# A change to a kernel

A Trainium2 kernel in raw Bass. Each change is traced through the code before it is run; then its result is given, and at the end why.

## The inputs

From the reference program:

~~~python
kernel_name = 'mk_gnn_preln_d1_gnn_r8_cac31f'
_drawn_inputs = setup_inputs
def setup_inputs(seed: int=0):
    np.random.seed(seed)
    _w = jnp.asarray
    def _rec_inputs():
        import jax
        import jax.numpy as jnp
        _gk = jax.random.key(seed)
        x = -0.0003713 + 1 * jax.random.normal(jax.random.fold_in(_gk, 1), (6250, 128), jnp.float32)
        _s = jax.random.randint(jax.random.fold_in(_gk, 2), (50000,), 0, 6250, jnp.int32)
        _d = jax.random.randint(jax.random.fold_in(_gk, 3), (50000,), 0, 6250, jnp.int32)
        _loop = jnp.arange(6250, dtype=jnp.int32)
        src = jnp.concatenate([_s, _d, _loop])
        dst = jnp.concatenate([_d, _s, _loop])
        _o = jnp.argsort(dst, stable=True)
        src = src[_o]
        dst = dst[_o]
        edge_type_8 = jax.random.randint(jax.random.fold_in(_gk, 12), (106250,), 0, 8, jnp.int32)
        return (x, src, dst, edge_type_8)
    x, src, dst, edge_type_8 = _rec_inputs()
    def _L0_gnn_setup():
        import jax, jax.numpy as jnp
        import numpy as np
        N_NODES = 12500
        N_EDGES = 75000
        DIM = 128
        NUM_RELS = 8
        key = jax.random.key(seed)
        k_x, k_ei, k_et, k_w, k_root = jax.random.split(key, 5)
        x = jax.random.normal(k_x, (N_NODES, DIM), dtype=jnp.float32)
        edge_index = jax.random.randint(k_ei, (2, N_EDGES), 0, N_NODES, dtype=jnp.int64)
        edge_type = jax.random.randint(k_et, (N_EDGES,), 0, NUM_RELS, dtype=jnp.int64)
        W = jax.random.normal(k_w, (NUM_RELS, DIM, DIM), dtype=jnp.float32) * 0.05
        W_root = jax.random.normal(k_root, (DIM, DIM), dtype=jnp.float32) * 0.05
        bias = jnp.zeros((DIM,), dtype=jnp.float32)
        return {'x': x, 'W': W, 'W_root': W_root, 'bias': bias, 'edge_index': edge_index, 'edge_type': edge_type}
    _L0_gnn_all = _L0_gnn_setup()
    _L0_gnn_in = {k: v for k, v in _L0_gnn_all.items() if k in ('W', 'W_root', 'bias')}
    del _L0_gnn_all
    return {'x': x, 'src': src, 'dst': dst, 'edge_type_8': edge_type_8, 'L0_gnn_W': _L0_gnn_in['W'], 'L0_gnn_W_root': _L0_gnn_in['W_root'], 'L0_gnn_bias': _L0_gnn_in['bias']}
def setup_inputs(seed=0):
    import zlib
    import numpy as np
    out = dict(_drawn_inputs(seed))
    spreads = {'L0_gnn_bias': (0.0, 0.1)}
    factors = {}
    for name, (base, spread) in spreads.items():
        noise = np.random.default_rng([zlib.crc32(name.encode()), seed]).standard_normal(out[name].shape)
        drawn = base * np.exp(spread * noise) if base else spread * noise
        out[name] = jnp.asarray(drawn.astype(out[name].dtype))
    for name, factor in factors.items():
        out[name] = (out[name] * factor).astype(out[name].dtype)
    return out
~~~

## The kernel

This version passes the check below. Parts that the changes do not touch are left out, as marked.

~~~python
from contextlib import ExitStack
from math import ceil, floor, sqrt
import numpy as np
import concourse.bass as bass
from concourse import mybir
P = 128
F = 128
R = 8
N = 6250
E = 106250
WHOLE = 48
SPARE = 5
RAW = P + SPARE
TILES = WHOLE + ceil((E - WHOLE * P) / RAW)
GT = 3
GROUPS = 5
IT = GT * GROUPS
BLK = 116
ITERS = ceil(TILES / IT)
BLOCKS = ceil(N / BLK)
LAG = 2
GALL = ceil(TILES / GT)
ENDG = (ITERS - 1) * GROUPS
TAILB = range(BLOCKS - LAG - 2, BLOCKS)
ENDB = TAILB[0]
ENDI = ITERS - 2
EARLY = ENDI * GROUPS
# ... lines 28 to 36 left out
RING = 5
LIVE = 4
SEG = BLK * R
RC = 126
RG = RC // GT
CHUNKS = ceil(TILES / RC)
# ... lines 43 to 56 left out
WINDOWS = [window(j) for j in range(GT)]
WINN = WINDOWS[-1][1]
WIN = WINN * R
OHW = max(b - a for a, b in WINDOWS) * R
SPAN = RING * BLK
TRASH = ceil(BLOCKS * SEG / P) * P
INV_STEPS = 3
# ... lines 64 to 69 left out
ZERO_CUTS = (0, 200, LIVE * BLK, SPAN + WINN)
# ... lines 71 to 74 left out
LOOPS = 16
SLOTS = 32
ABOVE = 4096.0
LOOP_FLAG = 1024.0
# ... lines 79 to 88 left out
def rgcn(nc, x, src, dst, etype, w, w_root, bias, out):
# ... lines 90 to 93 left out
    with ExitStack() as ctx:
        def sb(name, shape, dt=f32):
            return ctx.enter_context(nc.sbuf_tensor(name, shape, dt))
        def pb(name, shape, dt=f32):
            return ctx.enter_context(nc.psum_tensor(name, shape, dt))
        def sem(name):
            return ctx.enter_context(nc.semaphore(name))
        x_all = sb("x_all", [P, BLOCKS, F])
# ... lines 102 to 132 left out
        top = sb("top", [RC, CHUNKS, SLOTS])
        words_i = sb("words_i", [P, 2 * RC], i32)
        key_i = sb("key_i", [P, 2 * RC], i32)
# ... lines 136 to 143 stand in the diff
        onehot = sb("onehot", [P, IT, OHW])
        loophot = sb("loophot", [GT * SLOTS, GROUPS, WIN], bf16)
        loop_far = sb("loop_far", [GT * SLOTS, WIN])
        ring = sb("ring", [P, 2, R, SPAN + WINN])
        blk = sb("blk", [P, R, BLK])
# ... lines 149 to 152 left out
        h_own = sb("h_own", [P, F])
        hT = sb("hT", [P, BLK])
        tail_hT = sb("tail_hT", [P, len(TAILB), BLK])
# ... lines 156 to 162 stand in the diff
        ident = sb("ident", [P, P])
        ones = sb("ones", [P, P])
        ones_bf = sb("ones_bf", [P, P], bf16)
        flags_bf = sb("flags_bf", [GT * SLOTS, P], bf16)
        iota = sb("iota", [P, WIN])
        zeros = sb("zeros", [P, SEG])
# ... lines 169 to 176 stand in the diff
        row_bad = sb("row_bad", [RC, 4, CHUNKS])
        row_ok = sb("row_ok", [RC, CHUNKS])
        row_gap = sb("row_gap", [RC, 4, CHUNKS])
# ... lines 180 to 201 left out
        acc = pb("acc", [P, GROUPS, 2, 256])
        fin = pb("fin", [P, 2, 512])
        zp = pb("zp", [P, 512])
# ... lines 205 to 211 stand in the diff
        pads, ident_made, iota_made, laps_made, low_made, rows_made = (
            sem("pads"), sem("ident_made"), sem("iota_made"), sem("laps_made"), sem("low_made"), sem("rows_made"))
        eps_made, ones_made, zeros_made, ring_cleared, top_made = (
            sem("eps_made"), sem("ones_made"), sem("zeros_made"), sem("ring_cleared"), sem("top_made"))
        table_loaded = sem("table_loaded")
        stats_done, aggr_done, std_ready, rstd_done, norm_ready = (
            sem("stats_done"), sem("aggr_done"), sem("std_ready"), sem("rstd_done"), sem("norm_ready"))
        h_ready, h_stored = sem("h_ready"), sem("h_stored")
# ... lines 220 to 224 left out
        src0_i, base_ready, minus_base_ready = sem("src0_i"), sem("base_ready"), sem("minus_base_ready")
        laps_ready, at_ready, near_step = sem("laps_ready"), sem("at_ready"), sem("near_step")
# ... lines 227 to 231 left out
        onehot_ready, loop_far_ready, loophot_ready = sem("onehot_ready"), sem("loop_far_ready"), sem("loophot_ready")
        gathered = [sem(f"gathered{j}") for j in range(2 * IT)]
        group_summed, group_added = sem("group_summed"), sem("group_added")
        passed = sem("passed")
        fold_done, summed, slot_clear = sem("fold_done"), sem("summed"), sem("slot_clear")
        own_T, own_sb, own_part_made, blk_made = sem("own_T"), sem("own_sb"), sem("own_part_made"), sem("blk_made")
        cnt_T, cnt_sb, inv_step = sem("cnt_T"), sem("cnt_sb"), sem("inv_step")
        z_low, z_root, z_high = sem("z_low"), sem("z_root"), sem("z_high")
        term_added, y_ready, stored = sem("term_added"), sem("y_ready"), sem("stored")
# ... lines 241 to 246 stand in the diff
        g_idx_ready, g_gathered, g_keys, g_spread = sem("g_idx_ready"), sem("g_gathered"), sem("g_keys"), sem("g_spread")
        g_eq_ready, g_summed, g_put_ready, g_put_written = (
            sem("g_eq_ready"), sem("g_summed"), sem("g_put_ready"), sem("g_put_written"))
        g_in, g_sums_in, g_means, g_T = sem("g_in"), sem("g_sums_in"), sem("g_means"), sem("g_T")
        g_own, g_own_T, g_own_sb, g_means_sb, g_z, g_y, g_stored = (
            sem("g_own"), sem("g_own_T"), sem("g_own_sb"), sem("g_means_sb"), sem("g_z"), sem("g_y"), sem("g_stored"))
# ... lines 253 to 272 left out
        def terms_before(b):
            return (ADDS - 1) * b
# ... lines 275 to 284 left out
        leadT = acc_flat[0:RC, 1024:1024 + CHUNKS]
        baseT = acc_flat[:, 2048:2048 + CHUNKS * RG]
        fin_flat = fin[:, :, :].rearrange("p a w -> p (a w)")
        lapsT = fin_flat[0:1, 0:GALL]
        src0T = zp[:, 0:WHOLE]
        wordsT = acc_flat[:, 1536:1536 + 2 * RC]
        loopsT = acc_flat[0:GT * SLOTS, 0:2 * RG]
# ... lines 292 to 298 stand in the diff
            def rows_of(v, t, rows, chunks, w, step=RAW):
                ap = [[step, rows], [1, w]] if chunks is None else [[step, rows], [RC * step, chunks], [1, w]]
                return bass.AP(v.tensor, start_of(t), ap)
            def chunks(a, v):
# ... lines 303 to 305 left out
                sp.dma_start(e_rows_i[:, a, 1:CHUNKS - 1, 0:w], rows_of(v, RC, RC, CHUNKS - 2, w)).then_inc(done, 16)
# ... lines 307 to 387 left out
        def _(pool):
            nc.gpsimd.memset(ident[:, :], 0.0).then_inc(ident_made, 1)
            pool.wait_ge(ident_made, 1)
            nc.gpsimd.affine_select(out=ident[:, :], in_=ident[:, :], compare_op=ALU.not_equal, fill=1.0,
                                    base=0, pattern=[[-1, P]], channel_multiplier=1).then_inc(ident_made, 1)
            for a, v in ((0, 0), (1, PAD_DST), (2, PAD_TYPE)):
                nc.gpsimd.memset(e_rows_i[:, a, CHUNKS - 1, :], v).then_inc(pads, 1)
            nc.gpsimd.memset(x_all[:, LC, :], 0.0).then_inc(pads, 1)
            for nodes in (x_all, h_all):
                nc.gpsimd.memset(nodes[:, BLOCKS - 1, :], 0.0).then_inc(pads, 1)
            nc.gpsimd.iota(iota[:, :], [[1, WIN]], base=0, channel_multiplier=0,
                           allow_small_or_imprecise_dtypes=True).then_inc(iota_made, 1)
            nc.gpsimd.iota(laps_at[:, :], [[1, 1]], base=SPAN, channel_multiplier=SPAN,
# ... lines 401 to 409 stand in the diff
            pool.wait_ge(src0_i, 1)
# ... lines 411 to 426 left out
            with pool.If(general):
                nc.gpsimd.memset(g_low[:, :], 1.0).then_inc(g_const, 1)
                pool.wait_ge(g_const, 1)
                nc.gpsimd.affine_select(out=g_low[:, :], in_=g_low[:, :], compare_op=ALU.is_gt, fill=0.0,
                                        base=0, pattern=[[-1, P]], channel_multiplier=1).then_inc(g_const, 1)
# ... lines 432 to 434 left out
                with pool.Fori(0, RAW_TILES) as t:
# ... lines 436 to 442 left out
                    nc.gpsimd.indirect_dma_start(
                        out=sums, out_offset=bass.IndirectOffsetOnAxis(ap=g_put[:, :], axis=0),
                        in_=g_v[:, :], in_offset=None, compute_op=ALU.add).then_inc(g_added, 16)
        @block.scalar
        def _(act):
# ... lines 448 to 453 stand in the diff
                nc.scalar.activation(std[:, at], mv[:, at, 1], ACT.Sqrt, bias=eps[:, :]).then_inc(std_ready, 1)
            def tile_deviations(q):
                at = slice(q * GT, (q + 1) * GT)
                act.wait_ge(t_aggr_done, q + 1)
                nc.scalar.activation(t_std[:, at], t_mv[:, at, 1], ACT.Sqrt, bias=eps[:, :]).then_inc(t_std_ready, 1)
            def typed_offsets(c):
                nc.scalar.activation(e_rows[:, 2, c, 0:RAW], e_rows_i[:, 2, c, 0:RAW], ACT.Identity,
                                     bias=minus_base[:, c:c + 1], scale=float(WINN)).then_inc(type_conv, 1)
            deviations(0)
            for k in range(NORM_STEPS):
# ... lines 464 to 471 left out
                act.wait_ge(norm_ready, k + 1)
# ... lines 473 to 484 stand in the diff
                c0, n = PARTS[part]
# ... lines 486 to 496 left out
            def tile_h(q):
                act.wait_ge(t_norm_ready, q + 1)
                for t in range(q * GT, (q + 1) * GT):
                    nc.scalar.activation(hg[:, slot_of(t), :], hg[:, slot_of(t), :], ACT.Relu, bias=t_nmr[:, t:t + 1],
                                         scale=t_rstd[:, t:t + 1]).then_inc(t_h_ready, 1)
# ... lines 502 to 536 left out
            def iteration(i):
                b = block_of(i, LAG)
                slot = ring_slot(b) if b is not None else None
                for q in range(GROUPS):
# ... lines 541 to 554 left out
                    if b is not None:
                        if q == 3:
                            own_to_sbuf(b)
                        if q == 4:
                            counts_to_sbuf(b)
                            clear(b, slot, 1)
                            clear(b, slot, 0)
                    if part_at(i, q, 3, 2) is not None:
                        words_to_sbuf(part_at(i, q, 3, 2))
                    if static(i, STATICS - 2) and q == 2:
                        act.wait_ge(tail_T, 1)
                        nc.scalar.activation(tail_hT[:, :, :].rearrange("p b n -> p (b n)"), tailT,
# ... lines 567 to 579 stand in the diff
            act.wait_ge(flag_ready, 1)
            general = act.value_load(flag[0:1, 0:1], min_val=0, max_val=1)
            with act.If(general):
                def block_h(b, n):
# ... lines 584 to 592 left out
                    for r in range(R):
                        at = (r % (R // 2)) * BLK
                        nc.scalar.activation(blk[:, r, 0:n], fin[:, r // (R // 2), at:at + n], ACT.Copy).then_inc(g_means_sb, 1)
                block_h(0, BLK)
                with act.Fori(1, BLOCKS - 1) as b:
                    block_h(b, BLK)
                block_h(BLOCKS - 1, LASTN)
        @block.vector
# ... lines 601 to 607 stand in the diff
            nc.vector.tensor_copy(src_i[:, 0:WHOLE], src0T).then_inc(src0_i, 1)
            def moments(k):
                dve.wait_ge(x_in[k], 16 * (len(REST_CUTS) if k == NORM_STEPS - 1 else 1))
                for c in range(NORM_CUTS[k], NORM_CUTS[k + 1]):
                    last = nc.vector.bn_stats(stats[:, c, :], x_all[:, c, :])
                last.then_inc(stats_done, 1)
# ... lines 614 to 616 left out
                for c in range(NORM_CUTS[k], NORM_CUTS[k + 1]):
                    last = nc.vector.bn_aggr(mv[:, c, :], stats[:, c, :])
# ... lines 619 to 626 left out
            def tile_moments(q):
                for t in range(q * GT, (q + 1) * GT):
                    dve.wait_ge(gathered[t], 16)
                    last = nc.vector.bn_stats(t_stats[:, t, :], hg[:, slot_of(t), :])
                last.then_inc(t_stats_done, 1)
                dve.wait_ge(t_stats_done, q + 1)
                for t in range(q * GT, (q + 1) * GT):
                    last = nc.vector.bn_aggr(t_mv[:, t, :], t_stats[:, t, :])
# ... lines 635 to 651 left out
            def first_ranks():
                dve.wait_ge(rows_made, 1)
                nc.vector.tensor_scalar(off1[:, :], row_at[:, :], WHOLE - 0.5, 1000.0, ALU.is_lt, ALU.mult).then_inc(off_step, 1)
                nc.vector.tensor_scalar(off2[:, :], row_at[:, :], TILES - 1.5, 1000.0, ALU.is_gt, ALU.mult).then_inc(off_step, 1)
                dve.wait_ge(off_step, 2)
                nc.vector.scalar_tensor_tensor(out=off[:, :], in0=off1[:, :], scalar=1.0, in1=off2[:, :],
                                               op0=ALU.add, op1=ALU.add).then_inc(off_step, 1)
                dve.wait_ge(off_step, 3)
                nc.vector.tensor_tensor(rank_from[:, :], dst_of[:, :, 0], off[:, :], ALU.subtract).then_inc(off_step, 1)
                dve.wait_ge(off_step, 4)
# ... lines 662 to 668 stand in the diff
                return instruction.then_inc(prep_step, 1)
            def prep_done():
# ... lines 671 to 700 left out
            def spare_into_hole(part, k):
# ... lines 702 to 706 left out
                last = nc.vector.tensor_tensor(words[:, 0:n, 0:P], words[:, 0:n, 0:P], fill[:, k % 2, 0:n, :], ALU.add)
# ... lines 708 to 790 left out
            dve.wait_ge(key_ready, 1)
            dve.wait_ge(loop_key_ready, 1)
# ... lines 793 to 809 stand in the diff
                    rows, cols = slice(p0 // GROUPS, (p1 - 1) // GROUPS + 1), slice(p0 % GROUPS, (p1 - 1) % GROUPS + 1)
                    span = lambda v: v.rearrange("p (i q) -> p i q", q=cols.stop - cols.start)
                    last = nc.vector.scalar_tensor_tensor(out=at_i[:, rows, cols], in0=span(lapsT[:, p0 - 2:p1 - 2]),
                                                          scalar=-float(SPAN), in1=span(near[0:1, p0 - 2:p1 - 2]),
# ... lines 814 to 820 stand in the diff
                dve.load(at, at_i[0:1, bass.ds(i, 1), q0:q1].rearrange("p a q -> p (a q)"))
                return q0 * [None] + [dve.snap(reg, donate=True, min_val=0, max_val=SPAN - 1) for reg in at]
            def onehots(i, q, n, between):
                g = i * GROUPS + q
                if isinstance(g, int) and g in PART_GROUPS:
                    dve.wait_ge(key_ready, PART_GROUPS.index(g) + 1)
                    dve.wait_ge(loop_key_ready, PART_GROUPS.index(g) + 1)
                for j in range(n):
                    t = q * GT + j
                    a, e = WINDOWS[j]
                    nc.vector.tensor_scalar(onehot[:, t, 0:(e - a) * R].rearrange("p (r n) -> p r n", r=R), by_node[:, :, a:e],
                                            key_f[:, bass.ds(i * IT + t, 1)], None,
                                            ALU.is_equal).then_inc(onehot_ready, 1)
                    if between:
                        between.pop(0)()
            def add_group(g, q, place, cleared_slots=None):
                at = bass.ds(place, WINN)
                if cleared_slots is not None:
                    dve.wait_ge(slot_clear, cleared_slots)
                if not static(g):
                    dve.wait_ge(group_added, g)
                dve.wait_ge(group_summed, g + 1)
                nc.vector.tensor_tensor(ring[:, :, :, at], ring[:, :, :, at],
                                        acc[:, q, :, :].rearrange("p a (r n) -> p a r n", r=R),
                                        ALU.add).then_inc(group_added, 1)
# ... lines 846 to 862 left out
            def make_block(b):
                slot = bass.ds((b % RING) * BLK, BLK)
                dve.wait_ge(own_T, b + 1)
                for half, z_done in ((0, z_low), (1, z_high)):
                    rs = slice(half * (R // 2), (half + 1) * (R // 2))
# ... lines 868 to 893 left out
            def add_terms(b, terms):
                x_b = x_all[0:BLK, bass.ds(b, 1), :].rearrange("p a f -> p (a f)")
                def term(k):
                    def step():
# ... lines 898 to 917 left out
            def iteration(i):
                b, done = block_of(i, LAG), block_of(i, LAG + 1)
                at = None if static(i) else places_of(i)
                for q in range(GROUPS):
# ... lines 922 to 936 left out
                    if static(i):
                        if q == 0:
                            windows_in_ring()
                        if q == 1:
# ... lines 941 to 947 stand in the diff
                        finish_sums(b, min(i * GROUPS, GALL) if isinstance(i, int) else i * GROUPS)
# ... lines 949 to 1008 left out
            def rows_in_order():
                checked(nc.vector.tensor_scalar(row_bad[:, 0, :], row_gap[:, 0, :], from_node[:, 0:1], None, ALU.is_lt))
                checked(nc.vector.tensor_scalar(row_bad[:, 1, :], row_gap[:, 1, :], to_node[:, 0:1], None, ALU.is_ge))
# ... lines 1012 to 1014 left out
                checked(nc.vector.tensor_tensor(row_bad[:, :, :], row_bad[:, :, :],
# ... lines 1016 to 1023 stand in the diff
                checks_done()
            def whole_order():
                n = len(PARTS)
                limits = [(k * n, (k + 1) * n, limit, cmp) for k, (limit, cmp) in enumerate(
                    ((0.5, ALU.is_gt), (-1.5, ALU.is_lt), (0.5, ALU.is_gt), (-0.5, ALU.is_lt)))]
                limits.append((C1, C1 + 1, 0.5, ALU.is_gt))
                limits += [(C1 + 1 + c, C1 + 2 + c, limit, ALU.is_gt if op == ALU.max else ALU.is_lt)
                           for c, (values, op, limit) in enumerate(PLACE_LIMITS)]
                for c, e, limit, cmp in limits:
                    last = nc.vector.tensor_scalar(bad[:, c:e], ext[:, c:e], limit, None, cmp)
# ... lines 1034 to 1036 left out
            def add_tail_roots():
                x_tail = x_all[0:BLK, TAILB[0]:, :].rearrange("p b f -> p (b f)")
                dve.wait_ge(tail_root, 1)
                nc.vector.tensor_tensor(x_tail, tail_roots, x_tail, ALU.add).then_inc(tail_root_added, 1)
            def parts_ready():
                dve.wait_ge(key_ready, len(PARTS))
                dve.wait_ge(loop_key_ready, len(PARTS))
# ... lines 1044 to 1064 stand in the diff
                nc.vector.tensor_scalar(tail_unflag[:, at, :], tail_cntT[k], LOOP_FLAG / 2, 1.0 - LOOP_FLAG, ALU.is_ge,
                                        ALU.mult).then_inc(tail_inv_step, 1)
                dve.wait_ge(tail_inv_step, INV_STEPS * k + 1)
                nc.vector.scalar_tensor_tensor(out=tail_cnt1[:, at, :], in0=tail_cntT[k], scalar=1.0, in1=tail_unflag[:, at, :],
                                               op0=ALU.max, op1=ALU.add).then_inc(tail_inv_step, 1)
                dve.wait_ge(tail_inv_step, INV_STEPS * k + 2)
# ... lines 1071 to 1096 stand in the diff
                onehots(ENDI, 0, GT, inverse_counts(b0 - 1))
                add_group(EARLY - 2, 3, at[0])
                onehots(ENDI, 1, GT, add_terms(b0 - 1, range(0, 3)))
                add_group(EARLY - 1, 4, at[1])
                finish_sums(b0, EARLY)
                finish_sums(b1, EARLY)
                in_turn(add_terms(b0 - 1, range(3, ADDS)))
                make_last_block(b0)
# ... lines 1105 to 1117 stand in the diff
                dve.wait_ge(bad_sum, 1)
                nc.vector.tensor_scalar(flag[:, :], badT, 1.0, None, ALU.min).then_inc(flag_ready, 1)
# ... lines 1120 to 1132 stand in the diff
            general = dve.value_load(flag[0:1, 0:1], min_val=0, max_val=1)
            with dve.If(general):
# ... lines 1135 to 1138 left out
                chained(nc.vector.memset(g_h[:, F:VW], 0.0), 1)
# ... lines 1140 to 1177 left out
                def block_means(b, n, first_step):
# ... lines 1179 to 1183 left out
                    for r in range(R):
                        last = nc.vector.tensor_scalar(g_s[0:n, r, 0:F], g_s[0:n, r, 0:F], g_c[0:n, r:r + 1], None, ALU.mult)
# ... lines 1186 to 1194 left out
        def _(pe):
# ... lines 1196 to 1229 left out
            def sums_of(i, q, n):
                g = i * GROUPS + q
                if not static(i):
                    pe.wait_ge(group_added, g - GROUPS + 1)
                both = acc[:, q, :, :].rearrange("p a (r n) -> p a r n", r=R)
                for j in range(n):
                    t = q * GT + j
                    a, e = WINDOWS[j]
                    hot = onehot[:, t, 0:(e - a) * R]
                    pe.wait_ge(onehot_ready, i * IT + t + 1)
                    slot = slot_of(i * IT + t)
                    if from_x(i, q):
                        pe.wait_ge(t_h_ready, i * IT + t + 1)
                    else:
                        pe.wait_ge(gathered[slot], 16 * uses_to(i * IT + t))
                    nc.tensor.matmul(both[:, 0, :, a:e], hg[:, slot, :], hot.rearrange("p (r n) -> p r n", r=R),
                                     start=(j == 0), stop=(j == n - 1), skip_group_check=True)
                    halves = hot.bitcast(bf16).rearrange("p (r n h) -> p r n h", r=R, h=2)[:, :, :, 1]
                    nc.tensor.matmul(both[:, 1, :, a:e], ones_bf[:, :], halves,
                                     start=False, stop=False, skip_group_check=True)
                pe.wait_ge(loophot_ready, g + 1)
                nc.tensor.matmul(acc[:, q, 1, :], flags_bf[:, :], loophot[:, q, :],
                                 start=False, stop=True, skip_group_check=True).then_inc(group_summed, 1)
# ... lines 1253 to 1265 left out
            def relations(b, r0, r1, done):
                if r0 == 0 and done is None:
                    pe.wait_ge(blk_made, 2 * b + 2)
                if not static(b) and r0 == R // 2:
                    pe.wait_ge(y_ready, b)
                for r in range(r0, r1):
                    at = (r % (R // 2)) * F
                    last = nc.tensor.matmul(fin[0:BLK, r // (R // 2), at:at + F], blk[:, r, :], w_sb[:, r, :],
                                            start=True, stop=True)
                if done is not None:
                    last.then_inc(done, 1)
# ... lines 1277 to 1325 left out
            def tail_transposes():
                pe.wait_ge(group_added, (STATICS - 2) * GROUPS - 1)
                for k, b in enumerate(TAILB):
                    last = nc.tensor.transpose(tailT[:, k * BLK:(k + 1) * BLK], h_all[0:BLK, b, :], ident[0:BLK, 0:BLK])
                last.then_inc(tail_T, 1)
            def tail_products():
                pe.wait_ge(group_added, (STATICS - 1) * GROUPS - 1)
                for k, b in enumerate(TAILB):
                    to = tail_roots[:, k * F:(k + 1) * F]
                    nc.tensor.matmul(to, tail_hT[:, k, :], wr_sb[:, :], start=True, stop=False)
                    last = nc.tensor.matmul(to, ones[0:1, 0:BLK], bias_sb[:, :], start=False, stop=True)
                last.then_inc(tail_root, 1)
            def tail_counts(k, b, n):
                pe.wait_ge(summed, b + n)
                for j in range(n):
                    at = ((b + j) % RING) * BLK
                    for r in range(R):
# ... lines 1343 to 1353 stand in the diff
                root_of(b0 - 1)
# ... lines 1355 to 1365 stand in the diff
                pe.wait_ge(group_added, EARLY + 3)
                nc.tensor.matmul(badT, bad1[:, :], ones[:, 0:1], start=True, stop=True).then_inc(bad_sum, 1)
                sums_of(ITERS - 1, 0, GT)
# ... lines 1369 to 1376 stand in the diff
            with pe.If(general):
                with pe.Fori(0, RAW_TILES) as t:
                    pe.wait_ge(g_keys, t + 1)
                    nc.tensor.matmul(fin[:, 0, 0:P], g_key[:, :], ident[:, :], start=True, stop=True).then_inc(g_spread, 1)
                    pe.wait_ge(g_eq_ready, t + 1)
                    pe.wait_ge(g_gathered, 16 * (t + 1))
                    nc.tensor.matmul(fin[:, 1, 0:VW], g_eq[:, :], g_h[:, :], start=True, stop=True).then_inc(g_summed, 1)
                def block_out(b, n):
# ... lines 1385 to 1387 left out
                    for r in range(R):
                        at = (r % (R // 2)) * BLK
                        last = nc.tensor.transpose(fin[:, r // (R // 2), at:at + n], g_s[0:n, r, 0:F], ident[0:n, 0:n])
# ... lines 1391 to 1413 left out
~~~

## The check

Each version is built for the chip and then run in the instruction-level simulator with its race detector on. The run must end, and the outputs must be finite and agree with the reference within bounds. A version can fail by a data race, a semaphore race, a deadlock, NaN or inf, wrong values, a read of memory that it has not written, or a refusal by the build. The simulator fills memory that was never written with NaN and refuses most reads of bytes that still belong to an earlier tile.

## Change 1, to the kernel above

~~~diff
--- before.py
+++ after.py
@@ -136,8 +136,8 @@
         src_i = sb("src_i", [P, CHUNKS * RC], i32)
         key_f = sb("key_f", [P, CHUNKS * RC])
         loop_key = sb("loop_key", [GT * SLOTS, CHUNKS * RG])
-        base = sb("base", [P, CHUNKS * RG])
-        near = sb("near", [P, GALL])
+        base = sb("base", [P, max(CHUNKS * RG, ITERS * GROUPS)])
+        near = sb("near", [P, ITERS * GROUPS])
         laps = sb("laps", [P, GALL])
         at_i = sb("at_i", [1, ITERS, PLACES], i32)
         hg = sb("hg", [P, 2 * IT, F])
@@ -156,7 +156,7 @@
         tail_unflag = sb("tail_unflag", [BLK, len(TAILB), R])
         tail_cnt1 = sb("tail_cnt1", [BLK, len(TAILB), R])
         tail_inv = sb("tail_inv", [BLK, len(TAILB), R])
-        even = sb("even", [BLK, F])
+        tail_term = sb("tail_term", [BLK, R, F])
         w_sb = sb("w_sb", [P, R, F])
         wr_sb = sb("wr_sb", [P, F])
         bias_sb = sb("bias_sb", [1, F])
@@ -169,8 +169,8 @@
         eps = sb("eps", [P, 1])
         hole = sb("hole", [P, 1])
         laps_at = sb("laps_at", [P, 1])
-        low = sb("low", [P, ITERS * GROUPS])
-        dev = sb("dev", [P, GALL])
+        low = sb("low", [P, ITERS])
+        dev = sb("dev", [P, ITERS * GROUPS])
         in_group = sb("in_group", [RC, GT])
         from_node = sb("from_node", [RC, 1])
         to_node = sb("to_node", [RC, 1])
@@ -205,7 +205,6 @@
         own_part = fin[:, 0, 0:R // 2 * BLK].rearrange("p (r n) -> p r n", r=R // 2)
         cntT = zp[0:BLK, P:P + R]
         ownT = zp[:, 256:256 + BLK]
-        tail_own = zp[:, 0:R // 2 * BLK].rearrange("p (r n) -> p r n", r=R // 2)
         src0_in, consts_in = sem("src0_in"), sem("consts_in")
         edges_in = [sem("src_in"), sem("dst_in"), sem("type_in")]
         x_in = [sem(f"x_in{c}") for c in range(NORM_STEPS)]
@@ -241,6 +240,7 @@
         tail_T, tail_hT_ready, tail_root, tail_root_added, tail_cnt_T, tail_inv_step = (
             sem("tail_T"), sem("tail_hT_ready"), sem("tail_root"), sem("tail_root_added"), sem("tail_cnt_T"),
             sem("tail_inv_step"))
+        tail_terms_made, tail_z = sem("tail_terms_made"), sem("tail_z")
         check_step, bad_ready, bad_sum, flag_ready = sem("check_step"), sem("bad_ready"), sem("bad_sum"), sem("flag_ready")
         g_zeroed, g_added, g_step, g_const = sem("g_zeroed"), sem("g_added"), sem("g_step"), sem("g_const")
         g_edges, g_padded = sem("g_edges"), sem("g_padded")
@@ -292,7 +292,10 @@
         badT = acc_flat[0:1, 1024:1025]
         tailT = acc_flat[:, 1536:1536 + len(TAILB) * BLK]
         tail_roots = acc_flat[0:BLK, 1536:1536 + len(TAILB) * F]
+        tail_zs = [zp[0:BLK, k * F:(k + 1) * F] for k in range(len(TAILB))]
+        tail_by_dve = [R - 2 if b == BLOCKS - 1 else R for b in TAILB]
         tail_cntT = [acc_flat[0:BLK, at:at + n * R].rearrange("p (b r) -> p b r", r=R) for at, n in ((2048, 2), (1536, 1), (2048, 1))]
+        by_iteration = lambda v: v[:, 0:ITERS * GROUPS].rearrange("p (i q) -> p i q", q=GROUPS)
         heads_of = ident[0:RC, 0:RC].rearrange("p (g j) -> p g j", j=GT)
         @block.sync
         def _(sp):
@@ -401,9 +404,8 @@
                            allow_small_or_imprecise_dtypes=True).then_inc(laps_made, 1)
             nc.gpsimd.iota(row_at[:, :], [[RC, CHUNKS]], base=0, channel_multiplier=1,
                            allow_small_or_imprecise_dtypes=True).then_inc(rows_made, 1)
-            nc.gpsimd.iota(low[:, :], [[BLK, ITERS], [0, GROUPS]], base=-BLK, channel_multiplier=0,
+            nc.gpsimd.iota(low[:, :], [[BLK, ITERS]], base=-BLK, channel_multiplier=0,
                            allow_small_or_imprecise_dtypes=True).then_inc(low_made, 1)
-            nc.gpsimd.memset(zeros[:, :], 0.0).then_inc(zeros_made, 1)
             nc.gpsimd.memset(ones[:, :], 1.0).then_inc(ones_made, 1)
             nc.gpsimd.memset(ones_bf[:, :], 1.0).then_inc(ones_made, 1)
             nc.gpsimd.memset(flags_bf[:, :], LOOP_FLAG).then_inc(ones_made, 1)
@@ -448,6 +450,14 @@
             act.wait_ge(eps_made, 1)
             nc.scalar.activation(std[:, 0:1], eps[:, :], ACT.Sqrt).then_inc(table_loaded, 1)
             act.wait_ge(table_loaded, 1)
+            nc.scalar.activation(zeros[:, :], eps[:, :].to_broadcast([P, SEG]), ACT.Copy, scale=0.0).then_inc(zeros_made, 1)
+            act.wait_ge(zeros_made, 1)
+            def clear_columns(step):
+                at = slice(ZERO_CUTS[step], ZERO_CUTS[step + 1])
+                for a in range(2):
+                    nc.scalar.activation(ring[:, a, :, at], zeros[:, 0:at.stop - at.start].unsqueeze(1)
+                                         .to_broadcast([P, R, at.stop - at.start]), ACT.Copy).then_inc(ring_cleared, 1)
+            clear_columns(0)
             def deviations(k):
                 at = slice(NORM_CUTS[k], NORM_CUTS[k + 1])
                 act.wait_ge(aggr_done, k + 1)
@@ -473,12 +483,6 @@
                 for c in range(NORM_CUTS[k], NORM_CUTS[k + 1]):
                     nc.scalar.activation(h_all[:, c, :], x_all[:, c, :], ACT.Relu, bias=nmr[:, c:c + 1],
                                          scale=rstd[:, c:c + 1]).then_inc(h_ready, 1)
-            def clear_columns(step):
-                at = slice(ZERO_CUTS[step], ZERO_CUTS[step + 1])
-                for a in range(2):
-                    nc.scalar.activation(ring[:, a, :, at], zeros[:, 0:at.stop - at.start].unsqueeze(1)
-                                         .to_broadcast([P, R, at.stop - at.start]), ACT.Copy).then_inc(ring_cleared, 1)
-            act.wait_ge(zeros_made, 1)
             clear_columns(1)
             act.wait_ge(src0_i, 1)
             def words_to_sbuf(part):
@@ -567,13 +571,30 @@
                                              ACT.Copy).then_inc(tail_hT_ready, 1)
                     if part_at(i, q, 3, 4) is not None:
                         keys_to_float(part_at(i, q, 3, 4))
+            def tail_terms(b, inverses):
+                k = b - ENDB
+                act.wait_ge(tail_inv_step, INV_STEPS * inverses)
+                if k:
+                    act.wait_ge(tail_z, k)
+                for half, z_done in ((0, z_low), (1, z_high)):
+                    act.wait_ge(z_done, b + 1)
+                    for r in range(half * (R // 2), min((half + 1) * (R // 2), tail_by_dve[k])):
+                        at = (r % (R // 2)) * F
+                        last = nc.scalar.activation(tail_term[:, r, :], fin[0:BLK, half, at:at + F], ACT.Copy,
+                                                    scale=tail_inv[:, k, r:r + 1])
+                    last.then_inc(tail_terms_made, 1)
             def end():
+                b0, b1, b2, b3 = TAILB
                 loop_onehot(EARLY + 1, 1)
                 loop_onehot(EARLY + 2, 2)
+                tail_terms(b0, 1)
                 loop_onehot(EARLY + 3, 3)
+                tail_terms(b1, 1)
                 loop_onehot(EARLY + 4, 4)
                 for q in range(2):
                     loop_onehot(ENDG + q, q)
+                tail_terms(b2, 2)
+                tail_terms(b3, 3)
             def all_sources():
                 act.wait_ge(src_ready, len(PARTS))
             run_iterations(act, iteration, end, all_sources)
@@ -601,7 +622,6 @@
         def _(dve):
             nc.vector.memset(eps[:, :], EPS).then_inc(eps_made, 1)
             nc.vector.memset(hole[:, :], HOLE).then_inc(eps_made, 1)
-            nc.vector.memset(ring[:, :, :, ZERO_CUTS[0]:ZERO_CUTS[1]], 0.0).then_inc(ring_cleared, 1)
             dve.wait_ge(src0_in, 16)
             nc.vector.tensor_copy(src0_rows[:, :], src0_rows_i[:, :]).then_inc(src0_f, 1)
             dve.wait_ge(src0_T, 1)
@@ -662,7 +682,7 @@
             def group_bases():
                 dve.wait_ge(base_T, 2)
                 nc.vector.tensor_scalar(minus_base[:, :], leadT, -1.0, None, ALU.mult).then_inc(minus_base_ready, 1)
-                nc.vector.tensor_copy(base[:, :], baseT).then_inc(base_ready, 1)
+                nc.vector.tensor_copy(base[:, 0:CHUNKS * RG], baseT).then_inc(base_ready, 1)
             steps = [0]
             def counted(instruction):
                 steps[0] += 1
@@ -793,17 +813,18 @@
             def windows_in_ring():
                 dve.wait_ge(low_made, 1)
                 dve.wait_ge(base_ready, 1)
-                nc.vector.tensor_tensor(dev[:, :], base[:, 0:GALL], low[:, 0:GALL], ALU.subtract).then_inc(near_step, 1)
+                low_of = low[:, :].unsqueeze(2).to_broadcast([P, ITERS, GROUPS])
+                nc.vector.tensor_tensor(by_iteration(dev), by_iteration(base), low_of, ALU.subtract).then_inc(near_step, 1)
                 dve.wait_ge(near_step, 1)
                 nc.vector.tensor_scalar(near[:, :], dev[:, :], 0.0, float(LIVE * BLK - WINN), ALU.max,
                                         ALU.min).then_inc(near_step, 1)
                 dve.wait_ge(near_step, 2)
                 nc.vector.tensor_scalar(near[:, EARLY:], near[:, EARLY:], float(BLK), None, ALU.max).then_inc(near_step, 1)
                 dve.wait_ge(near_step, 3)
-                nc.vector.tensor_tensor(near[:, :], near[:, :], low[:, 0:GALL], ALU.add).then_inc(near_step, 1)
+                nc.vector.tensor_tensor(by_iteration(near), by_iteration(near), low_of, ALU.add).then_inc(near_step, 1)
                 dve.wait_ge(laps_made, 1)
                 dve.wait_ge(near_step, 4)
-                nc.vector.tensor_scalar(laps[:, :], near[:, :], laps_at[:, 0:1], None, ALU.is_ge).then_inc(laps_ready, 1)
+                nc.vector.tensor_scalar(laps[:, :], near[:, 0:GALL], laps_at[:, 0:1], None, ALU.is_ge).then_inc(laps_ready, 1)
             def places():
                 dve.wait_ge(laps_T, 1)
                 for p0, p1 in ((2, GROUPS), (GROUPS, (ITERS - 1) * GROUPS), ((ITERS - 1) * GROUPS, GALL + 2)):
@@ -814,7 +835,7 @@
                                                           op0=ALU.mult, op1=ALU.add)
                 last.then_inc(at_ready, 1)
                 dve.wait_ge(at_ready, 1)
-                dve.wait_ge(ring_cleared, 3)
+                dve.wait_ge(ring_cleared, 4)
             by_node = iota[:, :].rearrange("p (r n) -> p r n", r=R)
             def places_of(i, q0=0, q1=GROUPS):
                 at = [dve.alloc_register(f"at{i if isinstance(i, int) else 'loop'}_{q}") for q in range(q0, q1)]
@@ -941,7 +962,7 @@
                             places()
                             at = places_of(i, 2)
                     if static(i, 2) and q == 2:
-                        dve.wait_ge(ring_cleared, 5)
+                        dve.wait_ge(ring_cleared, 6)
                     if not isinstance(g, int) or g >= 2:
                         add_group(g - 2, (q - 2) % GROUPS, at[q], 2 * (done + 1) if q == 2 and done is not None else None)
                     if q == 1 and b is not None:
@@ -1016,8 +1037,8 @@
                                                 row_ok[:, :].unsqueeze(1).to_broadcast([RC, 4, CHUNKS]), ALU.mult))
                 checks_done()
                 checked(nc.vector.tensor_reduce(ext[0:RC, C1:C1 + 1], row_bad[:, :, :], AX.XY, ALU.max))
-            PLACE_LIMITS = ((dev[:, :], ALU.max, LIVE * BLK - WINN + 0.5), (dev[:, :], ALU.min, -0.5),
-                            (dev[:, EARLY:], ALU.min, BLK - 0.5), (base[:, 0:1], ALU.max, 0.5))
+            PLACE_LIMITS = ((dev[:, 0:GALL], ALU.max, LIVE * BLK - WINN + 0.5), (dev[:, 0:GALL], ALU.min, -0.5),
+                            (dev[:, EARLY:GALL], ALU.min, BLK - 0.5), (base[:, 0:1], ALU.max, 0.5))
             def places_in_order():
                 for c, (values, op, limit) in enumerate(PLACE_LIMITS):
                     checked(nc.vector.tensor_reduce(ext[:, C1 + 1 + c:C1 + 2 + c], values, AX.X, op))
@@ -1044,21 +1065,22 @@
             def in_turn(steps):
                 for step in steps:
                     step()
-            def make_last_block(b):
+            def make_last_half(b, half):
                 slot = slice((b % RING) * BLK, (b % RING) * BLK + BLK)
                 h_b = tail_hT[:, b - ENDB, :].unsqueeze(1).to_broadcast([P, R // 2, BLK])
-                dve.wait_ge(summed, b + 1)
-                dve.wait_ge(y_ready, b)
-                if b == ENDB:
-                    dve.wait_ge(tail_hT_ready, 1)
-                for half, z_done in ((0, z_low), (1, z_high)):
-                    rs = slice(half * (R // 2), (half + 1) * (R // 2))
-                    dve.wait_ge(blk_made, 2 * b + half)
-                    nc.vector.scalar_tensor_tensor(out=tail_own, in0=ring[:, 1, rs, slot], scalar=LOOP_FLAG / 2, in1=h_b,
-                                                   op0=ALU.is_ge, op1=ALU.mult).then_inc(own_part_made, 1)
-                    dve.wait_ge(z_done, b)
-                    dve.wait_ge(own_part_made, 2 * b + half + 1)
-                    nc.vector.tensor_tensor(blk[:, rs, :], ring[:, 0, rs, slot], tail_own, ALU.add).then_inc(blk_made, 1)
+                rs = slice(half * (R // 2), (half + 1) * (R // 2))
+                if half == 0:
+                    dve.wait_ge(summed, b + 1)
+                    if b == ENDB:
+                        dve.wait_ge(tail_hT_ready, 1)
+                dve.wait_ge((z_low, z_high)[half], b)
+                nc.vector.scalar_tensor_tensor(out=blk[:, rs, :], in0=ring[:, 1, rs, slot], scalar=LOOP_FLAG / 2, in1=h_b,
+                                               op0=ALU.is_ge, op1=ALU.mult).then_inc(own_part_made, 1)
+                dve.wait_ge(own_part_made, 2 * b + half + 1)
+                nc.vector.tensor_tensor(blk[:, rs, :], ring[:, 0, rs, slot], blk[:, rs, :], ALU.add).then_inc(blk_made, 1)
+            def make_last_block(b):
+                make_last_half(b, 0)
+                make_last_half(b, 1)
             def last_inverses(k, b, n):
                 at = slice(b - ENDB, b - ENDB + n)
                 dve.wait_ge(tail_cnt_T, k + 1)
@@ -1071,26 +1093,22 @@
                 nc.vector.reciprocal(tail_inv[:, at, :], tail_cnt1[:, at, :]).then_inc(tail_inv_step, 1)
                 dve.wait_ge(tail_inv_step, INV_STEPS * (k + 1))
             def add_last_terms(b):
-                x_b = x_all[0:BLK, b, :]
-                dve.wait_ge(z_low, b + 1)
-                if b == ENDB:
+                k = b - ENDB
+                if k == 0:
                     dve.wait_ge(tail_root_added, 1)
-                for r in range(R):
-                    z = fin[0:BLK, r // (R // 2), (r % (R // 2)) * F:(r % (R // 2) + 1) * F]
-                    by = tail_inv[:, b - ENDB, r:r + 1]
-                    if r == R // 2:
-                        dve.wait_ge(z_high, b + 1)
-                    if r == 0:
-                        dve.wait_ge(y_ready, b)
-                        nc.vector.tensor_scalar(even[:, :], z, by, None, ALU.mult).then_inc(term_added, 1)
-                    else:
-                        to = x_b if r % 2 else even[:, :]
-                        if r > 1:
-                            dve.wait_ge(term_added, terms_before(b) + r - 1)
-                        nc.vector.scalar_tensor_tensor(out=to, in0=z, scalar=by, in1=to,
-                                                       op0=ALU.mult, op1=ALU.add).then_inc(term_added, 1)
-                dve.wait_ge(term_added, terms_before(b + 1))
-                nc.vector.tensor_tensor(x_b, even[:, :], x_b, ALU.add).then_inc(y_ready, 1)
+                if tail_by_dve[k] < R:
+                    dve.wait_ge(z_high, b + 1)
+                for j, r in enumerate(range(tail_by_dve[k], R)):
+                    if j:
+                        dve.wait_ge(term_added, terms_before(ENDB) + j)
+                    at = (r % (R // 2)) * F
+                    nc.vector.scalar_tensor_tensor(out=x_all[0:BLK, b, :], in0=fin[0:BLK, r // (R // 2), at:at + F],
+                                                   scalar=tail_inv[:, k, r:r + 1], in1=x_all[0:BLK, b, :],
+                                                   op0=ALU.mult, op1=ALU.add).then_inc(term_added, 1)
+                if tail_by_dve[k] < R:
+                    dve.wait_ge(term_added, terms_before(ENDB) + R - tail_by_dve[k])
+                dve.wait_ge(tail_z, k + 1)
+                nc.vector.tensor_tensor(x_all[0:BLK, b, :], tail_zs[k], x_all[0:BLK, b, :], ALU.add).then_inc(y_ready, 1)
             def end():
                 b0, b1, b2, b3 = TAILB
                 at, at_last = places_of(ENDI), places_of(ITERS - 1, 0, GALL + 2 - (ITERS - 1) * GROUPS)
@@ -1105,13 +1123,13 @@
                 add_group(EARLY, 0, at[2], 2 * b0)
                 onehots(ENDI, 2, GT, [])
                 last_inverses(0, b0, 2)
+                make_last_block(b1)
+                onehots(ENDI, 3, GT, [])
+                add_group(EARLY + 1, 1, at[3])
                 add_last_terms(b0)
-                onehots(ENDI, 3, GT, [])
-                make_last_block(b1)
-                add_group(EARLY + 1, 1, at[3])
-                add_last_terms(b1)
                 onehots(ENDI, 4, GT, [])
                 add_group(EARLY + 2, 2, at[4])
+                add_last_terms(b1)
                 for q in range(2):
                     onehots(ITERS - 1, q, GT, [])
                 add_group(EARLY + 3, 3, at_last[0])
@@ -1120,13 +1138,14 @@
                 add_group(EARLY + 4, 4, at_last[1])
                 finish_sums(b2, ENDG)
                 make_last_block(b2)
+                last_inverses(1, b2, 1)
                 add_group(ENDG, 0, at_last[2])
-                last_inverses(1, b2, 1)
-                add_last_terms(b2)
                 add_group(ENDG + 1, 1, at_last[3])
                 finish_sums(b3, GALL)
-                make_last_block(b3)
+                make_last_half(b3, 0)
                 last_inverses(2, b3, 1)
+                make_last_half(b3, 1)
+                add_last_terms(b2)
                 add_last_terms(b3)
             run_iterations(dve, iteration, end, parts_ready)
             dve.wait_ge(flag_ready, 1)
@@ -1343,11 +1362,27 @@
                         last = nc.tensor.transpose(tail_cntT[k][:, j, r:r + 1], ring[0:1, 1, r, at:at + BLK], ident[0:1, 0:1])
                 last.then_inc(tail_cnt_T, 1)
             def last_relations(b):
-                pe.wait_ge(blk_made, 2 * b + 1)
-                pe.wait_ge(y_ready, b)
-                relations(b, 0, R // 2, z_low)
-                pe.wait_ge(blk_made, 2 * b + 2)
-                relations(b, R // 2, R, z_high)
+                k = b - ENDB
+                for half, z_done in ((0, z_low), (1, z_high)):
+                    pe.wait_ge(blk_made, 2 * b + half + 1)
+                    if k:
+                        pe.wait_ge(tail_terms_made, 2 * (k - 1) + half + 1)
+                    else:
+                        pe.wait_ge(y_ready, b)
+                    for r in range(half * (R // 2), (half + 1) * (R // 2)):
+                        at = (r % (R // 2)) * F
+                        last = nc.tensor.matmul(fin[0:BLK, half, at:at + F], blk[:, r, :], w_sb[:, r, :], start=True, stop=True)
+                    last.then_inc(z_done, 1)
+            def add_up(b):
+                k = b - ENDB
+                for half in range(2):
+                    pe.wait_ge(tail_terms_made, 2 * k + half + 1)
+                    if k == 0:
+                        pe.wait_ge(y_ready, b)
+                    for r in range(half * (R // 2), min((half + 1) * (R // 2), tail_by_dve[k])):
+                        last = nc.tensor.matmul(tail_zs[k], ident[0:BLK, 0:BLK], tail_term[:, r, :],
+                                                start=(r == 0), stop=(r == tail_by_dve[k] - 1))
+                last.then_inc(tail_z, 1)
             def end():
                 b0, b1, b2, b3 = TAILB
                 relations(b0 - 1, R // 2 - 1, R // 2, z_low)
@@ -1355,11 +1390,13 @@
                 relations(b0 - 1, R // 2, R, z_high)
                 sums_of(ENDI, 0, GT)
                 tail_counts(0, b0, 2)
+                sums_of(ENDI, 1, GT)
                 last_relations(b0)
-                sums_of(ENDI, 1, GT)
                 sums_of(ENDI, 2, GT)
+                add_up(b0)
                 last_relations(b1)
                 sums_of(ENDI, 3, GT)
+                add_up(b1)
                 pe.wait_ge(tail_inv_step, 2)
                 sums_of(ENDI, 4, GT)
                 pe.wait_ge(bad_ready, 1)
@@ -1369,8 +1406,10 @@
                 tail_counts(1, b2, 1)
                 last_relations(b2)
                 sums_of(ITERS - 1, 1, GT)
+                add_up(b2)
                 tail_counts(2, b3, 1)
                 last_relations(b3)
+                add_up(b3)
             run_iterations(pe, iteration, end, check_sum)
             pe.wait_ge(flag_ready, 1)
             general = pe.value_load(flag[0:1, 0:1], min_val=0, max_val=1)
~~~

### Trace

1. Hunks in order.
 - `base`, `near` and `dev` are resized to cover `ITERS * GROUPS` columns; `low` shrinks to `[P, ITERS]`. `even` is replaced by `tail_term` `[BLK, R, F]`.
 - The PSUM alias `tail_own` is removed. Semaphores `tail_terms_made` and `tail_z` are added. `tail_zs` gives four 128-column slices of `zp`.
 - Pool's memset of `zeros` moves to ACT, and so does DVE's memset of ring columns 0..199. The `ring_cleared` waits go from 3 and 5 to 4 and 6.
 - `windows_in_ring` uses a broadcast `low`.
 - In the tail, ACT scales relation products into `tail_term`, PE sums them with `ident` into `zp`, and DVE adds the sum to `x_all`. The `end()` lists are changed on three engines.

2. Constants. TILES = 48 + ceil(100106/133) = 801, ITERS = 54, BLOCKS = 54, GALL = 267, ITERS*GROUPS = 270. TAILB = 50..53, ENDI = 52, EARLY = 260, ENDG = 265. CHUNKS = 7, RG = 42, so `base` keeps 294 columns.

3. Are columns 267..269 of `base` written? `nc.vector.tensor_copy(base[:, 0:CHUNKS * RG], baseT)` writes 294 columns, the same copy as before. `dev` and `near` are written across all 270 by `by_iteration`. `low` at iteration i is -116 + 116i, the value the old pattern gave each of its five groups. `laps` reads `near[:, 0:GALL]`, and the limits stop at GALL, so the three extra columns reach no decision. This closes.

4. Start-up clears. ACT waits `eps_made` 1, whose first increment follows the `eps` memset. It then writes `zeros` as eps times 0.0 and waits `zeros_made` 1. Step 0 clears columns 0..199 from `zeros[:, 0:200]`, which lies inside SEG = 928. Each step increments `ring_cleared` twice: 2, 4, 6. `places()` now waits 4 (columns up to 464) before the first `add_group`, and iteration 2 waits 6. The old values were 1, 3, 5, so the shift by one is consistent. Other readers of `zeros` lie in left-out lines; the final count is still 1.

5. `make_last_half`. Can it overwrite `blk` while PE reads it? `dve.wait_ge((z_low, z_high)[half], b)` means block b-1's half has finished; for b = 50 both reach 50 from `relations(b0 - 1, ...)`. The first write leaves the own part in `blk`, the wait is `own_part_made` 2b+half+1 as before, and the second op adds the ring in place at identical addresses. PE waits `blk_made` 2b+half+1. This closes.

6. Is `fin` rewritten too early? `last_relations(51)` half 0 waits `tail_terms_made` 1 and half 1 waits 2, which are ACT's reads of block 50's halves. For block 53 the waits are 5 and 6. Block 50 waits `y_ready` 50, which follows the old term reads. DVE reads `fin` only for block 53, and nothing in the tail rewrites it. This closes.

7. `tail_term` reuse. `tail_terms` waits `tail_z` k, so all of block k-1's matmuls are complete. `add_up` waits 2k+1, then 2k+2. ACT's scale is `tail_inv`, guarded by `tail_inv_step` 3, 3, 6, 9 for the four blocks, which matches `last_inverses(0, b0, 2)`, `(1, ...)` and `(2, ...)`. For block 53 `tail_by_dve` is 6: half 1 covers r = 4, 5, so `last` exists, and stop falls at r = 5.

8. Accumulation bits. Each `tail_zs[k]` group is one run on PE, with no other matmul into `zp` inside it. The Trainium skill (PSUM) says a first matmul clears the bits of the whole bank and leaves the data; earlier groups are closed by then, so their sums stay. `add_up(b0)` waits `y_ready` 50 before its first matmul, so block 49's root term has been consumed.

9. Values and counts. `term_added` stands at `terms_before(50)` after block 49. Blocks 50..52 add nothing to it; block 53 adds two, with waits +1 and +2. The last op has one PSUM operand and one SBUF operand. `x_all` already contains the root product and bias, guarded by `tail_root_added`. The result is x plus root plus eight scaled products, in a different summation order.

10. Deadlock trace.
 - PE: sums 260, counts 0, sums 261, relations 50, sums 262, `add_up(b0)`. ACT has issued the flags for 261 and 262 before `tail_terms(b0, 1)`. DVE reaches `last_inverses(0)` after `add_group(EARLY)`, which needs sums 260.
 - `make_last_block(b1)` needs `z_low` and `z_high` 51, which do not depend on DVE's later work. Sums 263 need onehots 3 and ACT's flag 263, which is placed after `tail_terms(b0)`.
 - `add_last_terms(b1)` needs `tail_z` 2, after sums 263. `badT` needs `group_added` 263, from `add_group(EARLY + 2)`, which DVE issues before it waits for `bad_sum`.
 - At the end, `last_inverses(2)` needs `tail_cnt_T` 3, after `add_up(b2)`, whose inverses were made earlier. `add_last_terms(b2)` needs `tail_z` 3 and `add_last_terms(b3)` needs `tail_z` 4. No cycle appears.

11. PSUM banks. `zp` is one 2 KiB bank. DVE's read of `tail_zs[0]` comes after `make_last_block(b1)` and onehots 3, while `add_up(b1)` waits only on ACT's terms, not on `y_ready` 51. PE may therefore write columns 128..255 while DVE reads 0..127. `add_up(b2)` is safe, since its inverses follow `add_last_terms(b1)` on DVE. `add_up(b3)` against the read of `tail_zs[2]` is not ordered by a wait either. For block 53, DVE reads `fin[:, 1, 256:512]` while ACT may read `fin[:, 1, 0:256]`. The bytes are disjoint in every pair. The Trainium skill says two engines on one bank and quadrant at once collide on hardware, reads included, so this is a real exposure. It needs overlap in time.

12. How likely is that overlap? `add_up(b1)` must follow relations 51, sums 263 and ACT's scaling; by then DVE has three onehots and one ring add before its read. The order is not fixed. For blocks 52 and 53, DVE's read of `tail_zs[2]` can start right after the last `blk_made`, while PE still has eight matmuls and ACT's scaling ahead of `add_up(b3)`.

13. Space. `tail_term` adds 4096 bytes, `even` frees 512, `low` frees 864, and `near` and `dev` add 24: net +2744 bytes per partition. The total cannot be formed, because declarations are left out.

14. Weighing. Byte ordering, counts, reuse and progress all close. The riskiest new access is DVE's read of `tail_zs[0]` beside `add_up(b1)`. Its bytes are ordered by `dve.wait_ge(tail_z, k + 1)`; its bank is not. A report of that bank overlap would be the first failure. The forecast leans to a pass, with B as the alternative.

Verdict before the run: it passes the check (chance of passing: 60 in 100).

### Result

The version failed with a data race.

~~~text
PsumBankConflict: PSUM bank conflict (core 0): PE WRITE(zp) and the earlier DVE READ(zp) both use PSUM bank 7, partitions 0-31, and nothing orders them: the earlier instruction is DVE instruction #2253 and engine PE is only synchronized with DVE instructions through #2251.
Prior Instruction I-10580 : DVE TensorTensor wait:S[tail_z]>=1 out=[dt.float32@x_all_set+6400:[[6912, 116], [1, 128]]] in=[dt.float32@zp_set:[[512, 116], [1, 128]], dt.float32@x_all_set+6400:[[6912, 116], [1, 128]]] op=AluOpType.add  update:S[y_ready]++1
Current Instruction I-16219 :  PE Matmult wait:S[tail_terms_made]>=3 out=[dt.float32@zp_set+128:[[512, 116], [1, 128]]] in=[dt.float32@tail_term_set:[[1024, 116], [1, 128]], dt.float32@ident_set:[[128, 116], [1, 116]]] start_tensor_calc=True stop_tensor_calc=False tile_size=(128, 128) tile_position=(0, 0) 
~~~

## Trying a fix

Step 11 found this pair. DVE #2253 is the `tensor_tensor` of `add_last_terms(b0)` reading `tail_zs[0]`; PE's first matmul of `add_up(b1)` writes `zp_set+128` behind only `tail_terms_made` 3. The repair needs `y_ready` b there, plus ACT-before-DVE order on `fin` for block 53.

~~~diff
--- before.py
+++ after.py
@@ -1099,4 +1099,5 @@
                 if tail_by_dve[k] < R:
                     dve.wait_ge(z_high, b + 1)
+                    dve.wait_ge(tail_terms_made, 2 * k + 2)
                 for j, r in enumerate(range(tail_by_dve[k], R)):
                     if j:
@@ -1378,6 +1379,5 @@
                 for half in range(2):
                     pe.wait_ge(tail_terms_made, 2 * k + half + 1)
-                    if k == 0:
-                        pe.wait_ge(y_ready, b)
+                    pe.wait_ge(y_ready, b)
                     for r in range(half * (R // 2), min((half + 1) * (R // 2), tail_by_dve[k])):
                         last = nc.tensor.matmul(tail_zs[k], ident[0:BLK, 0:BLK], tail_term[:, r, :],
~~~

`y_ready` 51, 52 and 53 put DVE's previous `zp` read before each later `add_up`. Those reads need only `tail_z` 1, 2 and 3, all made earlier on PE, so no cycle arises. `tail_terms_made` 8 follows ACT's last `fin` read, and ACT does not depend on DVE's final block. No count or space changes. The remaining risk is a later fault that the first one hid, such as another bank pair or a left-out reader. Chance of passing: 86 in 100.

The patched version passed the check.

The run confirms that the check accepts both hunks together; the `fin` hunk is not proven alone, and the version was not run on a chip. The patch cures the fault. It gives up PE summing a block beside DVE's previous `zp` read, and ACT and DVE reading half 1 of `fin` together. "need only `tail_z` 1, 2 and 3" is false: `y_ready` 53 also follows `tail_cnt_T` 3. "ACT does not depend on DVE's final block" is false: it waits for `z_high` 54, behind `make_last_half(b3, 1)`. Neither dependency closes a cycle: PE issues `tail_counts(2, b3, 1)` before `add_up(b3)`, and DVE issues `make_last_half(b3, 1)` before its wait for `tail_terms_made` 8.

## Why change 1 failed

The deciding rule, from the check's message and the Trainium skill's PSUM page, is that accesses by two engines to one bank and quadrant must be ordered, even when their columns are disjoint. Before the change DVE scaled and added the terms of blocks 50 to 53 itself, and in the lines shown PE wrote nothing to `zp` for those blocks. That page reports `PSUM_COLLISION` and wrong reads when a TensorE write overlaps a VectorE read, so a chip run can go wrong.

The trace in hindsight. Step 12 asked how likely the overlap was, and step 14 forecast a pass although it wrote "its bank is not" ordered. An unordered bank pair was treated as one that counts only when it meets in time. A race detector asks for an order, and `if k == 0:` leaves none for `add_up(b1)` and `add_up(b3)`; only `add_up(b2)` is ordered another way, through its inverses, as step 11 says.

Step 12 also miscounts: the last `blk_made` releases only the four matmuls of half 1; half 0 is released by the one before. Its three onehots are no margin for `tail_zs[0]` either: sums 263, which come before `add_up(b1)` on PE, wait for them, so only the ring add can still stand before DVE's read.

The second pair of step 11, `tail_zs[2]` against `add_up(b3)`, was unordered too; `y_ready` 53 orders it in the patched version. The third, ACT and DVE both reading half 1 of `fin` for block 53, is ordered there by DVE's wait for `tail_terms_made` 8. The failing run reported neither, and it does not show whether the check would report two reads.

To carry over. When a change lets two engines access one PSUM bank in the same 32-partition quadrant, whatever the columns, find the chain of waits that orders the two accesses, and treat its absence as the failure instead of estimating the timing.
